# A change to a kernel

A Trainium2 kernel in raw Bass. Each change is traced through the code before it is run; then its result is given, and at the end why.

## The inputs

The reference program's inputs, by name, type and shape:

~~~text
x: float32 [64, 64, 128]
ctx_1024: float32 [64, 64, 128]
g_xattn: float32 [1]
g_ffn: float32 [1]
L0_xattn_ln1_g: float32 [128]
L0_xattn_ln1_b: float32 [128]
L0_xattn_ln2_g: float32 [128]
L0_xattn_ln2_b: float32 [128]
L0_xattn_Wq: float32 [128, 128]
L0_xattn_Wk: float32 [128, 128]
L0_xattn_Wv: float32 [128, 128]
L0_xattn_Wfc: float32 [128, 128]
L0_ffn_Wg: float32 [128, 8]
L0_ffn_Ws1: float32 [128, 256]
L0_ffn_Ws3: float32 [128, 256]
L0_ffn_Ws2: float32 [256, 128]
L0_ffn_We1: float32 [8, 128, 256]
L0_ffn_We3: float32 [8, 128, 256]
L0_ffn_We2: float32 [8, 256, 128]
~~~

## The kernel

This version passes the check below. Parts that the changes do not touch are left out, as marked.

~~~python
from contextlib import ExitStack
import concourse.bass as bass
from concourse import mybir
ALU = mybir.AluOpType
ACT = mybir.ActivationFunctionType
AX_X = mybir.AxisListType.X
F32 = mybir.dt.float32
F32R = mybir.dt.float32r
I32 = mybir.dt.int32
P = 128
EPS = 1e-5
def gated_attention_and_experts(nc, x, ctx_in, g_xattn, g_ffn, ln1_g, ln1_b, ln2_g, ln2_b,
                                wq, wk, wv, wfc, wg, ws1, ws3, ws2, we1, we3, we2, out, w_dram):
    B, L, D = x.shape
    E, _, F = we1.shape
    HEADS = 16
    HD = D // HEADS
    SCALE = float(HD) ** -0.5
    NT = B * L // P
    HG = HEADS // 2
    CG = HG * HD
    NE = E + 1
    FH = F // P
    CH = 4
    NC = NT // CH
    CT = CH * P
    UP = 2 * F
    EW = UP + FH * D
    WALL = NE * EW
    WSL = 2 * P
    SPLITS = WALL // WSL
    WS_FROM = NT - 1 - SPLITS
    T = B * L
# ... lines 34 to 48 stand in the diff
    assert B % 2 == 0 and L == 64 and D == P and WALL % WSL == 0 and 0 < WS_FROM < 6 and T % ROWS == 0 and NT == 32
# ... lines 50 to 63 stand in the diff
        xT_hi = sb("xT_hi", [P, NC, CT], F32R)
        xT_lo = sb("xT_lo", [P, NC, CT], F32R)
        wq_sb = sb("wq_sb", [P, D])
# ... lines 67 to 74 left out
        ident = sb("ident", [P, P])
        head_ab = sb("head_ab", [P, 2, HG])
        head_mask = sb("head_mask", [P, HG])
        stats = sb("stats", [P, 2, 6])
        mv = sb("mv", [P, 2, 2, 2])
# ... lines 80 to 82 left out
        rstd_b = sb("rstd_b", [P, 2, 2])
        scale_in = sb("scale_in", [P, 2, 2])
        minus_half = sb("minus_half", [P, 2])
        eps = sb("eps", [P, 2])
        norm = sb("norm", [P, 2, 2, D])
# ... lines 88 to 100 left out
        mv2 = sb("mv2", [P, 2, 2])
        xT_f32 = sb("xT_f32", [P, 2, D])
        order = sb("order", [P, E])
        top1 = sb("top1", [P, NT])
# ... lines 105 to 111 stand in the diff
        place = sb("place", [P, E * GT])
        carry = sb("carry", [P, NG + 1, E])
# ... lines 114 to 147 stand in the diff
        p_x2_turn = ps[:, 6, 0:D]
        p_x2_late = ps[:, 7, 0:D]
        p_q = ps[:, 1, 0:P]
# ... lines 151 to 157 left out
        p_totals = ps[:, 7, 2 * D + 64:2 * D + 64 + E]
        p_logit = ps[:, 7, 2 * D:2 * D + NT * E].rearrange("p (t e) -> p t e", e=E)
        x_in = [sem(f"x_in{i}") for i in range(4)]
        c_in = [sem(f"c_in{i}") for i in range(4)]
# ... lines 162 to 201 left out
        xT_f32_ready = sem("xT_f32_ready")
        xn2_ready = sem("xn2_ready")
        xn2_turned = sem("xn2_turned")
        xT_lo_ready = sem("xT_lo_ready")
        w_hi_ready = sem("w_hi_ready")
        w_split = sem("w_split")
        logits_ready = sem("logits_ready")
        gate_exp = sem("gate_exp")
        route = sem("route")
        g_ready = sem("g_ready")
# ... lines 212 to 218 stand in the diff
        rows_zero = sem("rows_zero")
        tables_ready = sem("tables_ready")
        table_step = sem("table_step")
# ... lines 222 to 225 left out
        slots_ready = sem("slots_ready")
        scattered = sem("scattered")
        wbuf_in = [sem(f"wbuf{i}_in") for i in range(WBUF)]
        xrows_in = [sem(f"xrows{i}_in") for i in range(XBUF)]
        rows_turned = sem("rows_turned")
        rows_hi = sem("rows_hi")
        rows_lo = sem("rows_lo")
        low_done = sem("low_done")
        yT_ready = sem("yT_ready")
# ... lines 235 to 240 stand in the diff
        block = stack.enter_context(nc.Block())
        FIRST, LAST = -3, NT + 5
# ... lines 243 to 253 left out
        def within(i):
            return not isinstance(i, int) or 0 <= i < NT
        def reused(i, n=2):
# ... lines 257 to 266 stand in the diff
        def w_down(n, low, f):
# ... lines 268 to 274 stand in the diff
        def splits(t):
            return not isinstance(t, int) or WS_FROM <= t < WS_FROM + SPLITS
# ... lines 277 to 295 stand in the diff
                    sp.wait_ge(w_in, 64)
            blocks = xs.rearrange("(n p r) d -> n p (r d)", p=P, r=ZROWS)
            def load_slice(j):
                if j >= RING:
                    sp.wait_ge(w_split, j - RING + 1)
                e, part = divmod(j, 3)
                if part < 2:
                    src = ((we1, we3)[part][e] if e < E else (ws1, ws3)[part])
                    to = w_raw[:, j % RING, :]
                else:
                    src = (we2[e] if e < E else ws2).rearrange("(h f) d -> f h d", f=P)
# ... lines 307 to 351 stand in the diff
                sp.dma_start(ot[:, o, :], x_sb[:, o, :]).then_inc(out_done, 16)
            sp.wait_ge(out_done, 16 * NC)
        @block.gpsimd
        def _(pool):
            pool.memset(ident[:, :], 0.0).then_inc(ident_zero, 1)
# ... lines 357 to 364 left out
            pool.affine_select(out=head_ab[:, :, :], in_=head_ab[:, :, :], compare_op=ALU.is_ge, fill=0.0,
                               base=HD - 1, pattern=[[CG, 2], [HD, HG]], channel_multiplier=-1).then_inc(mask_step, 1)
            pool.wait_ge(mask_step, 3)
            pool.tensor_tensor(head_mask[:, :], head_ab[:, 0, :], head_ab[:, 1, :], ALU.add).then_inc(mask_ready, 1)
            pool.wait_ge(mask_ready, 1)
            pool.iota(order[:, :], [[-1, E]], base=E, channel_multiplier=0,
                      allow_small_or_imprecise_dtypes=True).then_inc(consts_ready, 1)
            pool.memset(minus_half[:, :], -0.5)
            pool.memset(eps[:, :], EPS).then_inc(scale_step, 1)
# ... lines 374 to 385 stand in the diff
                                   pattern=[[-1, P]], channel_multiplier=1)
                pool.affine_select(out=earlier[:, :, :], in_=earlier[:, :, :], compare_op=ALU.is_ge, fill=0.0, base=-1,
                                   pattern=[[1, E], [-1, E]], channel_multiplier=0)
                for n, t in begins.items():
# ... lines 390 to 398 stand in the diff
                    pool.wait_ge(rows_zero, 16 * (XALL // (P * ZROWS)))
                for k in range(2):
                    pool.indirect_dma_start(out=xs, out_offset=bass.IndirectOffsetOnAxis(pos[:, k, i:i + 1], 0),
                                            in_=c_sb[:, i, :], in_offset=None).then_inc(scattered, 16)
            def variance_late(i, b):
                pool.wait_ge(aggr2_done, i + 1)
                pool.tensor_tensor(var_b_eps[:, 1:2], mv2[:, b, 1:2], eps[:, 0:1], ALU.add).then_inc(var2_done, 1)
# ... lines 406 to 411 left out
            def step(t, b):
# ... lines 413 to 460 left out
                if splits(t):
                    pool.wait_ge(w_hi_ready, t - WS_FROM + 1)
                    s = w_slice(t)
                    pool.tensor_tensor(w_lo[:, s], w_raw[:, (t - WS_FROM) % RING, :], w_hi[:, s].bitcast(F32),
                                       ALU.subtract).then_inc(w_split, 1)
                i = t - 3
                if isinstance(t, int) and t >= NT and within(i):
                    variance_late(i, m)
# ... lines 469 to 504 stand in the diff
                act.dma_start(t[:, :], src).then_inc(w_in, 16)
            for k, src in enumerate((ln1_g, ln1_b, ln2_g, ln2_b)):
# ... lines 507 to 512 left out
            def gate_exponentials(g):
                t0, t1 = GROUPS[g]
                if g > 0:
                    act.wait_ge(pos_ready, g)
                act.wait_ge(logits_ready, t1)
                act.activation(by_tile(gate_tmp[:, 0, 0:(t1 - t0) * E]), p_logit[:, t0:t1, :], ACT.Exp,
                               scale=-1.0).then_inc(gate_exp, 1)
# ... lines 520 to 587 left out
            def silu(n):
                for f in range(FH):
                    act.wait_ge(g_ready, n * FH + f + 1)
                    if n > 0:
                        act.wait_ge(h_done, (n - 1) * FH + f + 1)
                    else:
                        act.wait_ge(o_ready, NT)
                    act.activation(act_g[:, f, :], ps[:, up_bank(f, 0), :], ACT.Silu).then_inc(silu_done, 1)
            def high(n):
                for f in range(FH):
                    act.wait_ge(h_done, n * FH + f + 1)
                    if n >= 2:
# ... lines 600 to 607 stand in the diff
                if n >= 2:
                    act.wait_ge(y_turned, n - 1)
                act.activation(yT[:, n % 2, :], ps[:, 4 + n % 2, :], ACT.Copy).then_inc(yT_ready, 1)
            def unit(n):
# ... lines 612 to 626 stand in the diff
            dve.wait_ge(v_static, 1)
# ... lines 628 to 630 left out
            def then(instruction):
                count[0] += 1
                instruction.then_inc(route, 1)
                dve.wait_ge(route, count[0])
            def routing(g, part):
# ... lines 636 to 649 left out
                if part == 0:
                    if g == 0:
                        then(dve.tensor_scalar(gate3[:, :], gate[:, 1:2], 1.0 / 3.0, None, ALU.mult))
                        dve.wait_ge(tables_ready, 1)
                        dve.wait_ge(consts_ready, 2)
                    dve.wait_ge(gate_exp, g + 1)
                    then(dve.tensor_scalar(gt, gt, 1.0, None, ALU.add))
                    then(dve.reciprocal(gt, gt))
                    then(dve.tensor_reduce(top1[:, tiles], gt, AX_X, ALU.max))
# ... lines 659 to 664 stand in the diff
                    pick(gt2, top2[:, tiles], pick2)
                if part == 4:
# ... lines 667 to 673 left out
            def places(g):
                t0, t1 = GROUPS[g]
                tiles, m = slice(t0, t1), t1 - t0
                pick1, pick2, key = (by_tile(gate_tmp[:, k, 0:m * E]) for k in (2, 3, 4))
                at = place[:, 0:E * m].rearrange("p (e t) -> p e t", e=E)
                dve.wait_ge(ranked, g + 1)
                then(dve.tensor_tensor(at, p_rank[:, 0:E * m].rearrange("p (e t) -> p e t", e=E),
                                       region[:, :].unsqueeze(2).broadcast_to([P, E, m]), ALU.add))
                at = place[:, 0:E * m].rearrange("p (e t) -> p t e", e=E)
                then(dve.tensor_tensor(key, at, pick1, ALU.mult))
                then(dve.tensor_reduce(rank[:, tiles], key, AX_X, ALU.add))
                dve.tensor_copy(pos[:, 0, tiles], rank[:, tiles])
                then(dve.tensor_tensor(key, at, pick2, ALU.mult))
                then(dve.tensor_reduce(share[:, tiles], key, AX_X, ALU.add))
                dve.tensor_copy(pos[:, 1, tiles], share[:, tiles]).then_inc(pos_ready, 1)
            def shares():
# ... lines 690 to 722 stand in the diff
            def step(t, b):
# ... lines 724 to 753 left out
                if within(i):
                    dve.bn_stats(stats2[:, :], x_sb[:, i, :]).then_inc(stats2_done, 1)
                i = t + 3
                if within(i):
                    for k in range(4):
# ... lines 759 to 765 stand in the diff
                i = t - 4
                if within(i):
                    if within(t + 2):
# ... lines 769 to 781 stand in the diff
                                             op0=ALU.mult, op1=ALU.add).then_inc(x2_ready, 1)
# ... lines 783 to 800 left out
                if within(i):
# ... lines 802 to 804 left out
                    for s in range(2):
                        r = slice(L * s, L * s + L)
                        last = dve.tensor_tensor(
# ... lines 808 to 810 left out
                    last.then_inc(attn_ready, 1)
            def hidden(n):
                for f in range(FH):
# ... lines 814 to 879 stand in the diff
            combine()
        @block.tensor
        def _(pe):
            pe.wait_ge(consts_ready, 1)
            pe.wait_ge(w_in, 64)
            def count_before(g):
                t0, t1 = GROUPS[g]
                m = (t1 - t0) * E
                pe.wait_ge(counted, g + 1)
                pe.matmul(p_rank[:, 0:m], not_before[:, :], chosen[:, 0:m], start=True, stop=False)
                pe.matmul(p_rank[:, 0:m], ones[:, :], so_far[:, 0:m], start=False, stop=False)
                pe.matmul(p_rank[:, 0:m].rearrange("p (e t) -> p e t", e=E), ones[:, :],
                          carry[:, g, :].unsqueeze(2).broadcast_to([P, E, t1 - t0]), start=False,
                          stop=True).then_inc(ranked, 1)
            def step(t, b):
# ... lines 895 to 914 left out
                if within(t):
                    for g in range(2):
                        for s in range(2):
                            c = slice(CG * g, CG * g + CG)
                            o = slice(L * s, L * s + L)
                            last = pe.matmul(ps[o, 2 + g, :], qT[c, b, o],
                                             k_mask[c, b, s, :, :].rearrange("p h k -> p (h k)"), start=True, stop=True)
                    last.then_inc(s_ready, 1)
                if within(t - 3) or within(t - 6):
                    pe.wait_ge(x2_ready, min(t - 2, NT) if isinstance(t, int) else t - 2)
                i = t - 6
                if within(i):
                    pe.wait_ge(xT_f32_ready, i + 1)
                    pe.matmul(p_logit[:, i, :], xT_f32[:, b, :], wg_raw[:, :], start=True,
                              stop=True).then_inc(logits_ready, 1)
                i = t + 1
                if within(i):
# ... lines 932 to 970 left out
                if within(i):
                    pe.wait_ge(xn2_ready, i + 1)
                    if not within(t + 1) and reused(i, 1):
# ... lines 974 to 980 stand in the diff
                    pe.wait_ge(probT_done, i * 2 + 2)
                    if reused(i, 1):
                        pe.wait_ge(attn_ready, i)
                    for hp in range(NHP):
                        last = pe.matmul(p_o[:, hp, :, :].rearrange("p b v -> p (b v)"), probT[:, m, hp, :],
                                         v_mov[:, m, hp, :, :].rearrange("p b v -> p (b v)"), start=True, stop=True)
                    last.then_inc(o_ready, 1)
            def up_half(n, f):
                c = x_chunk(n)
                for which, done in ((1, u_ready), (0, g_ready)):
                    if n > 0:
                        pe.wait_ge(h_done if which else silu_done, (n - 1) * FH + f + 1)
                    o = ps[:, up_bank(f, which), :]
                    pe.matmul(o, w_up(n, False, which, f), xT_hi[:, c, :], start=True, stop=False)
# ... lines 995 to 1014 stand in the diff
                    hi = h_hi[:, m, f, :]
                    pe.matmul(o, w_down(n, False, f), hi, start=f == 0, stop=False)
                    pe.matmul(o, w_down(n, True, f), hi, start=False, stop=False)
# ... lines 1018 to 1031 stand in the diff
                if n == 0:
                    pe.wait_ge(xT_f32_ready, NT - 3)
                else:
                    pe.wait_ge(y_taken, n)
                for k in range(CH):
                    last = pe.transpose(ps[:, 6, k * P:(k + 1) * P], yT[:, n % 2, k * P:(k + 1) * P], ident[:, :])
                last.then_inc(y_turned, 1)
            def first():
                pe.wait_ge(xT_f32_ready, NT - 4)
                up_half(0, 1)
            def unit(n):
                if n == TAIL_UNIT + 1:
# ... lines 1044 to 1051 stand in the diff
                down(n)
                if n >= TURN_FROM:
                    turn_sums(n - 1)
            attention_steps(step, first, unit)
            expert_units(unit)
            turn_sums(UNITS - 1)
_INS = ['x', 'ctx_1024', 'g_xattn', 'g_ffn', 'L0_xattn_ln1_g', 'L0_xattn_ln1_b', 'L0_xattn_ln2_g', 'L0_xattn_ln2_b',
        'L0_xattn_Wq', 'L0_xattn_Wk', 'L0_xattn_Wv', 'L0_xattn_Wfc', 'L0_ffn_Wg', 'L0_ffn_Ws1', 'L0_ffn_Ws3',
        'L0_ffn_Ws2', 'L0_ffn_We1', 'L0_ffn_We3', 'L0_ffn_We2']
_OUTS = [((64, 64, 128), 'float32')]
# ... lines 1062 to 1078 left out
    got = tuple(r.results[0][f"out_{i}_dram"] for i in range(len(_OUTS)))
    return got[0]
~~~

## The check

Each version is built for the chip and then run in the instruction-level simulator with its race detector on. The run must end, and the outputs must be finite and agree with the reference within bounds. A version can fail by a data race, a semaphore race, a deadlock, NaN or inf, wrong values, a read of memory that it has not written, or a refusal by the build. The simulator fills memory that was never written with NaN and refuses most reads of bytes that still belong to an earlier tile.

## Change 1, to the kernel above

~~~diff
--- before.py
+++ after.py
@@ -34,15 +34,19 @@
     ROWS = CT
     SLOTS = (2 * T + E * (ROWS - 1)) // ROWS
     JMAX = T // ROWS
-    XROWS = (E - 1) * T + SLOTS * ROWS
-    ZROWS = 16
+    DYN = SLOTS - E
+    XROWS = (E - 1) * T + (DYN + 1) * ROWS
+    XW = D + 2
+    ZROWS = 8
+    YROWS = 2 * T + P * ZROWS
     XALL = -(-XROWS // (P * ZROWS)) * P * ZROWS
     WBUF = 3
     RING = 6
     XBUF = 4
     SHARED = NC
+    BEFORE = 6
     UNITS = SHARED + SLOTS
-    GROUPS = [(0, 16), (16, 24), (24, 32)]
+    GROUPS = [(0, 8), (8, 16), (16, 24), (24, 28), (28, 32)]
     NG = len(GROUPS)
     VW = 2 * HD + 2
     NHP = HEADS // 2
@@ -50,14 +54,15 @@
     xt = x.rearrange("(t b) l d -> (b l) t d", b=2)
     ct = ctx_in.rearrange("(t b) l d -> (b l) t d", b=2)
     ot = out.rearrange("(t b) l d -> (b l) t d", b=2)
-    xs = nc.dram_tensor("expert_rows", (XALL, D), F32).ap()
+    xs = nc.dram_tensor("expert_rows", (XALL, XW), F32).ap()
+    ys = nc.dram_tensor("token_sums", (YROWS, D), F32).ap()
     with ExitStack() as stack:
         def sb(name, shape, dt=F32):
             return stack.enter_context(nc.sbuf_tensor(name, shape, dt))
         def sem(name):
             return stack.enter_context(nc.semaphore(name))
         x_sb = sb("x_sb", [P, NT, D])
-        c_sb = sb("c_sb", [P, NT, D])
+        c_sb = sb("c_sb", [P, NT, XW])
         w_raw = sb("w_raw", [P, RING, WSL])
         w_hi = sb("w_hi", [P, WALL], F32R)
         w_lo = sb("w_lo", [P, WALL], F32R)
@@ -105,7 +110,7 @@
         top2 = sb("top2", [P, NT])
         rank = sb("rank", [P, NT])
         share = sb("share", [P, NT])
-        GT = 16
+        GT = max(z - a for a, z in GROUPS)
         gate_tmp = sb("gate_tmp", [P, 5, GT * E])
         chosen = sb("chosen", [P, E * GT])
         so_far = sb("so_far", [P, E * GT])
@@ -114,34 +119,38 @@
         pos = sb("pos", [P, 2, NT], I32)
         ones = sb("ones", [P, P])
         not_before = sb("not_before", [P, P])
-        begins = {n: sb(f"begins{n}", [P, E * n]) for n in (8, 16)}
+        zeros = sb("zeros", [P, ZROWS * XW])
+        begins = {n: sb(f"begins{n}", [P, E * n]) for n in (4, 8)}
         region = sb("region", [P, E])
-        steps512 = sb("steps512", [P, JMAX])
+        steps512 = sb("steps512", [P, JMAX - 1])
         earlier = sb("earlier", [P, E, E])
-        slot_id = sb("slot_id", [P, SLOTS])
-        slot_less = sb("slot_less", [P, SLOTS])
-        cmp_j = sb("cmp_j", [P, E, JMAX])
+        slot_id = sb("slot_id", [P, DYN])
+        slot_less = sb("slot_less", [P, DYN])
+        cmp_j = sb("cmp_j", [P, E, JMAX - 1])
         cmp_e = sb("cmp_e", [P, E, E])
-        cmp_s = sb("cmp_s", [P, SLOTS, E])
+        cmp_s = sb("cmp_s", [P, DYN, E])
         n_slots = sb("n_slots", [P, E])
         slot_from = sb("slot_from", [P, E])
-        slot_e = sb("slot_e", [P, SLOTS])
-        slot_c = sb("slot_c", [P, SLOTS])
-        slot_w = sb("slot_w", [P, SLOTS], I32)
-        slot_row = sb("slot_row", [P, SLOTS], I32)
+        slot_e = sb("slot_e", [P, DYN])
+        slot_c = sb("slot_c", [P, DYN])
+        slot_at = sb("slot_at", [P, DYN])
+        slot_w = sb("slot_w", [P, DYN], I32)
+        slot_row = sb("slot_row", [P, DYN], I32)
+        second = sb("second", [P, 2, CH])
+        y_at = sb("y_at", [P, SLOTS, CH], I32)
         wbuf_hi = sb("wbuf_hi", [P, WBUF, EW], F32R)
         wbuf_lo = sb("wbuf_lo", [P, WBUF, EW], F32R)
         h = prob[:, :, :, :].rearrange("p b h k -> p (b h k)")[:, 0:FH * CT].rearrange("p (f q) -> p f q", f=FH)
         yrows = prob[:, :, :, :].rearrange("p b h k -> p (b h k)")[:, FH * CT:2 * FH * CT].rearrange("p (m q) -> p m q", m=2)
         act_g = probT[:, :, :, :].rearrange("p b h q -> p (b h q)")[:, 0:FH * CT].rearrange("p (f q) -> p f q", f=FH)
         yT = k_mask[:, :, :, :, :].rearrange("p b s h k -> p (b s h k)")[:, 0:2 * CT].rearrange("p (m q) -> p m q", m=2)
-        xrows = c_sb[:, 0:XBUF * CH, :].rearrange("p (m k) d -> p m (k d)", m=XBUF)
+        xrows = c_sb[:, 0:XBUF * CH, :].rearrange("p (m k) d -> p m k d", m=XBUF)
+        got1 = c_sb[:, :, :].rearrange("p t d -> p (t d)")[:, 0:NT * D].rearrange("p (t d) -> p t d", d=D)
         got2 = xT_lo[:, :, :].bitcast(F32).rearrange("p c (k d) -> p (c k) d", d=D)
         h_hi = sb("h_hi", [P, 2, FH, CT], F32R)
         h_lo = sb("h_lo", [P, 2, FH, CT], F32R)
         def by_tile(v):
             return v.rearrange("p (t e) -> p t e", e=E)
-        zeros = h_lo[:, :, :, :].bitcast(F32).rearrange("p m f q -> p (m f q)")
         ps = stack.enter_context(nc.psum_tensor("ps", [P, 8, 512], F32))
         p_in = ps[:, 0, 0:2 * D].rearrange("p (a d) -> p a d", a=2)
         p_x2 = ps[:, 0, 2 * D:3 * D]
@@ -212,7 +221,6 @@
         u_ready = sem("u_ready")
         h_done = sem("h_done")
         h_hi_done = sem("h_hi_done")
-        h_lo_done = sem("h_lo_done")
         y_ready = sem("y_ready")
         silu_done = sem("silu_done")
         zeros_set = sem("zeros_set")
@@ -235,6 +243,9 @@
         y_turned = sem("y_turned")
         y_taken = sem("y_taken")
         ys_stored = [sem(f"ys{i}_stored") for i in range(2)]
+        second_found = sem("second_found")
+        scaled = sem("scaled")
+        shares_ready = sem("shares_ready")
         got = [sem(f"got{c}") for c in range(NC)]
         first_added = sem("first_added")
         result_ready = sem("result_ready")
@@ -257,10 +268,16 @@
             return not isinstance(i, int) or i >= n
         def up_bank(f, which):
             return 2 * (1 - f) + which
+        def slot_of(n):
+            return n - BEFORE if BEFORE <= n < BEFORE + SLOTS else None
+        def chunk_of(n):
+            return n if n < BEFORE else n - SLOTS
         def w_of(n, low):
-            if n < SHARED:
-                return (w_lo if low else w_hi)[:, E * EW:NE * EW]
-            return (wbuf_lo if low else wbuf_hi)[:, (n - SHARED) % WBUF, :]
+            s = slot_of(n)
+            if s is not None and s >= E:
+                return (wbuf_lo if low else wbuf_hi)[:, (s - E) % WBUF, :]
+            e = E if s is None else s
+            return (w_lo if low else w_hi)[:, e * EW:(e + 1) * EW]
         def w_up(n, low, which, f):
             at = which * F + f * P
             return w_of(n, low)[:, at:at + P]
@@ -268,7 +285,7 @@
             at = UP + f * D
             return w_of(n, low)[:, at:at + D]
         def x_chunk(n):
-            return n if n < SHARED else (n - SHARED) % 2
+            return chunk_of(n) if slot_of(n) is None else slot_of(n) % 2
         def xT_tile(t, i):
             flat = t[:, :, :].rearrange("p c t -> p (c t)")
             return flat[:, i * P:(i + 1) * P] if isinstance(i, int) else flat[:, bass.ts(i, P)]
@@ -277,19 +294,24 @@
         def w_slice(t):
             t = t - WS_FROM
             return slice(t * WSL, (t + 1) * WSL) if isinstance(t, int) else bass.ts(t, WSL)
-        GATE_STEP = [22, 30, None]
-        COUNT_STEP = [24, 32, None]
-        RANK_STEP = [25, 33, None]
+        GATE_STEP = [14, 22, 30, 34, None]
+        COUNT_STEP = [16, 24, 32, 36, None]
+        RANK_STEP = [17, 25, 33, 37, None]
         TAIL_UNIT = 4
         TURN_FROM = 1
         SLOT_AHEAD = 2
+        def scatter_tiles(t):
+            if 18 <= t < NT:
+                return range(t - 18, t - 17)
+            return {NT: [14], NT + 1: [15], NT + 2: [16, 17], NT + 3: [18, 19], NT + 4: [20, 21],
+                    NT + 5: [22, 23]}.get(t, [])
         def x2_bank(t):
             return p_x2 if t <= NT else p_x2_turn if t == NT + 1 else p_x2_late
         IN_FROM = [0, 4, 8, 20]
         @block.sync
         def _(sp):
             for k, (i0, i1) in enumerate(zip(IN_FROM, IN_FROM[1:] + [NT])):
-                sp.dma_start(c_sb[:, i0:i1, :], ct[:, i0:i1, :]).then_inc(c_in[k], 16)
+                sp.dma_start(c_sb[:, i0:i1, 0:D], ct[:, i0:i1, :]).then_inc(c_in[k], 16)
                 sp.dma_start(x_sb[:, i0:i1, :], xt[:, i0:i1, :]).then_inc(x_in[k], 16)
                 if k == 0:
                     sp.wait_ge(small_in, 16 * 7)
@@ -307,45 +329,49 @@
                     to = w_raw[:, j % RING, :].rearrange("p (h d) -> p h d", h=FH)
                 sp.dma_start(to, src).then_inc(w_slice_in[j % RING], 16)
             def clear_rows(n):
-                sp.dma_start(blocks[n], zeros).then_inc(rows_zero, 16)
+                sp.dma_start(blocks[n], zeros[:, :]).then_inc(rows_zero, 16)
             for j in range(SPLITS):
                 load_slice(j)
                 if j == RING - 1:
-                    sp.wait_ge(zeros_set, 1)
-                    for n in range(RING):
-                        clear_rows(n)
-                if RING <= j < XALL // (P * ZROWS):
-                    clear_rows(j)
-            def rows_of(table, s):
-                at = sp.value_load(slot_row[0:1, s:s + 1], min_val=0, max_val=XROWS - ROWS)
-                return table[bass.ds(at, ROWS), :].rearrange("(p r) d -> p (r d)", p=P)
+                    sp.wait_ge(zeros_set, 2)
+                if j >= RING:
+                    for n in range(4 * (j - RING), 4 * (j - RING) + 4):
+                        if n < XALL // (P * ZROWS):
+                            clear_rows(n)
             def load_rows(s):
+                at = s * T if s < E else sp.value_load(slot_row[0:1, s - E:s - E + 1], min_val=0, max_val=XROWS - ROWS)
                 if s >= XBUF:
-                    sp.wait_ge(rows_turned, s - XBUF + 1)
-                sp.dma_start(xrows[:, s % XBUF, :], rows_of(xs, s)).then_inc(xrows_in[s % XBUF], 16)
+                    sp.wait_ge(rows_lo, s - XBUF + 1)
+                rows = xs[at:at + ROWS, :] if s < E else xs[bass.ds(at, ROWS), :]
+                sp.dma_start(xrows[:, s % XBUF, :, :].rearrange("p k d -> p (k d)"),
+                             rows.rearrange("(p r) d -> p (r d)", p=P)).then_inc(xrows_in[s % XBUF], 16)
             def load_weights(s):
-                if s >= WBUF:
-                    sp.wait_ge(y_ready, SHARED + s - WBUF + 1)
-                e = sp.value_load(slot_w[0:1, s:s + 1], min_val=0, max_val=(E - 1) * EW)
+                b = (s - E) % WBUF
+                e = sp.value_load(slot_w[0:1, s - E:s - E + 1], min_val=0, max_val=(E - 1) * EW)
+                if s - E >= WBUF:
+                    sp.wait_ge(y_ready, BEFORE + s - WBUF + 1)
                 for to, of in ((wbuf_hi, w_hi), (wbuf_lo, w_lo)):
-                    sp.dma_start(to[:, s % WBUF, :].bitcast(F32),
-                                 of[:, bass.ds(e, EW)].bitcast(F32)).then_inc(wbuf_in[s % WBUF], 16)
-            def store_sums(s):
-                sp.wait_ge(y_taken, SHARED + s + 1)
-                sp.dma_start(rows_of(xs, s), yrows[:, s % 2, :]).then_inc(ys_stored[s % 2], 16)
+                    sp.dma_start(to[:, b, :].bitcast(F32), of[:, bass.ds(e, EW)].bitcast(F32)).then_inc(wbuf_in[b], 16)
+            sp.wait_ge(w_split, SPLITS)
             sp.wait_ge(slots_ready, 1)
-            sp.wait_ge(w_split, SPLITS)
-            for s in range(WBUF):
+            for s in range(E, E + WBUF):
                 load_weights(s)
             sp.wait_ge(scattered, 16 * 2 * NT)
-            for s in range(XBUF):
+            for s in range(XBUF + 2):
                 load_rows(s)
             for s in range(SLOTS):
-                if s + WBUF < SLOTS:
+                if s + XBUF + 2 < SLOTS:
+                    load_rows(s + XBUF + 2)
+                if E + WBUF <= s + WBUF < SLOTS:
                     load_weights(s + WBUF)
-                if s + XBUF < SLOTS:
-                    load_rows(s + XBUF)
-                store_sums(s)
+            for m in range(2):
+                sp.wait_ge(ys_stored[m], 64 * ((SLOTS + 1 - m) // 2))
+            sp.wait_ge(y_ready, UNITS)
+            for c in range(NC):
+                for k, to in enumerate((got1, got2)):
+                    at = k * T + c * CT
+                    sp.dma_start(to[:, c * CH:(c + 1) * CH, :].rearrange("p t d -> p (t d)"),
+                                 ys[at:at + CT, :].rearrange("(p r) d -> p (r d)", p=P)).then_inc(got[c], 16)
             for c in range(NC):
                 o = slice(c * CH, (c + 1) * CH)
                 sp.wait_ge(result_ready, c + 1)
@@ -374,12 +400,17 @@
             pool.wait_ge(scale_step, 1)
             SC = 6
             def tables():
-                pool.memset(zeros, 0.0).then_inc(zeros_set, 1)
+                pool.memset(zeros[:, :], 0.0).then_inc(zeros_set, 1)
+                pool.wait_ge(zeros_set, 1)
+                pool.iota(zeros[:, :].rearrange("p (r d) -> p r d", d=XW)[:, :, D], [[1, ZROWS]], base=T,
+                          channel_multiplier=ZROWS, allow_small_or_imprecise_dtypes=True).then_inc(zeros_set, 1)
+                pool.iota(c_sb[:, :, D].rearrange("p (c k) -> p c k", k=CH), [[CT, NC], [1, CH]], base=0,
+                          channel_multiplier=CH, allow_small_or_imprecise_dtypes=True)
                 pool.memset(ones[:, :], 1.0)
                 pool.memset(not_before[:, :], -1.0)
                 pool.memset(earlier[:, :, :], 1.0)
-                pool.memset(begins[8][:, :], 1.0)
-                pool.memset(begins[16][:, :], 1.0)
+                for b in begins.values():
+                    pool.memset(b[:, :], 1.0)
                 pool.memset(carry[:, 0, :], 0.0).then_inc(table_step, 1)
                 pool.wait_ge(table_step, 1)
                 pool.affine_select(out=not_before[:, :], in_=not_before[:, :], compare_op=ALU.is_ge, fill=0.0, base=0,
@@ -390,9 +421,9 @@
                     pool.memset(t[:, :].rearrange("p (e t) -> p e t", e=E)[:, :, 0:1], 0.0)
                 exact = dict(channel_multiplier=0, allow_small_or_imprecise_dtypes=True)
                 pool.iota(region[:, :], [[T, E]], base=0, **exact)
-                pool.iota(steps512[:, :], [[ROWS, JMAX]], base=0, **exact)
-                pool.iota(slot_id[:, :], [[1, SLOTS]], base=0, **exact)
-                pool.iota(slot_less[:, :], [[1, SLOTS]], base=-JMAX, **exact).then_inc(tables_ready, 1)
+                pool.iota(steps512[:, :], [[ROWS, JMAX - 1]], base=ROWS, **exact)
+                pool.iota(slot_id[:, :], [[1, DYN]], base=0, **exact)
+                pool.iota(slot_less[:, :], [[1, DYN]], base=1 - JMAX, **exact).then_inc(tables_ready, 1)
             def scatter(i):
                 pool.wait_ge(pos_ready, 1 + [i < z for _, z in GROUPS].index(True))
                 if i == 0:
@@ -469,36 +500,26 @@
                     scale_late(i, m)
                 if t == 0:
                     tables()
-                if 26 <= t < 38 and t - 26 < 12:
-                    scatter(t - 26)
-            def low(n):
-                for f in range(FH):
-                    pool.wait_ge(h_hi_done, n * FH + f + 1)
-                    pool.tensor_tensor(h_lo[:, n % 2, f, :], h[:, f, :], h_hi[:, n % 2, f, :].bitcast(F32),
-                                       ALU.subtract).then_inc(h_lo_done, 1)
+                for i in scatter_tiles(t):
+                    scatter(i)
+            def scatter_sums(n):
+                s = slot_of(n)
+                pool.wait_ge(y_taken, n + 1)
+                for k in range(CH):
+                    pool.indirect_dma_start(out=ys, out_offset=bass.IndirectOffsetOnAxis(y_at[:, s, k:k + 1], 0),
+                                            in_=yrows[:, s % 2, k * D:(k + 1) * D], in_offset=None).then_inc(
+                                                ys_stored[s % 2], 16)
             def unit(n):
-                if n == 0:
-                    for i in range(12, 16):
+                if n == TAIL_UNIT:
+                    for i in range(24, 28):
                         scatter(i)
-                if n == 1:
-                    for i in range(16, 24):
+                if n == TAIL_UNIT + 1:
+                    for i in range(28, 32):
                         scatter(i)
-                if n == TAIL_UNIT:
-                    for i in range(24, 32):
-                        scatter(i)
-                if SHARED <= n + 1 < UNITS:
-                    low(n + 1)
-            def gather():
-                for m in range(2):
-                    pool.wait_ge(ys_stored[m], 16 * ((SLOTS + 1 - m) // 2))
-                for i in range(NT):
-                    for k, to in enumerate((c_sb, got2)):
-                        pool.indirect_dma_start(out=to[:, i, :], out_offset=None, in_=xs,
-                                                in_offset=bass.IndirectOffsetOnAxis(pos[:, k, i:i + 1], 0)).then_inc(
-                                                    got[i // CH], 16)
+                if n >= TURN_FROM and slot_of(n - 1) is not None:
+                    scatter_sums(n - 1)
             attention_steps(step, lambda: None, unit)
             expert_units(unit)
-            gather()
         @block.scalar
         def _(act):
             for t, src in ((wq_sb, wq), (wk_sb, wk), (wv_sb, wv), (wfc_sb, wfc)):
@@ -600,8 +621,8 @@
                         act.wait_ge(y_ready, n - 1)
                     act.activation(h_hi[:, n % 2, f, :], h[:, f, :], ACT.Copy).then_inc(h_hi_done, 1)
             def high_rows(n):
-                act.wait_ge(rows_turned, n - SHARED + 1)
-                act.wait_ge(g_ready, (x_chunk(n) + 1 if n < SHARED + 2 else n - 1) * FH)
+                act.wait_ge(rows_turned, slot_of(n) + 1)
+                act.wait_ge(g_ready, (x_chunk(n) + 1 if slot_of(n) < 2 else n - 1) * FH)
                 act.activation(xT_hi[:, x_chunk(n), :], ps[:, 7, :], ACT.Copy).then_inc(rows_hi, 1)
             def take_sums(n):
                 act.wait_ge(y_ready, n + 1)
@@ -612,15 +633,24 @@
                 if n == 0:
                     high(0)
                 if n == TAIL_UNIT:
-                    gate_exponentials(2)
+                    gate_exponentials(NG - 1)
                 if n + 1 < UNITS:
                     silu(n + 1)
-                    if SHARED <= n + SLOT_AHEAD < UNITS:
+                    if slot_of(n + SLOT_AHEAD) is not None:
                         high_rows(n + SLOT_AHEAD)
                     high(n + 1)
                 take_sums(n)
+            def scale_sums():
+                for c in range(NC):
+                    act.wait_ge(got[c], 16 * 2)
+                    if c == 0:
+                        act.wait_ge(shares_ready, 1)
+                    for i in range(c * CH, (c + 1) * CH):
+                        last = act.activation(got1[:, i, :], got1[:, i, :], ACT.Copy, scale=top1[:, i:i + 1])
+                    last.then_inc(scaled, 1)
             attention_steps(step, lambda: silu(0), unit)
             expert_units(unit)
+            scale_sums()
         @block.vector
         def _(dve):
             dve.memset(v_mov[:, :, :, :, :], 0.0).then_inc(v_static, 1)
@@ -659,6 +689,7 @@
                 if part == 1:
                     pick(gt, top1[:, tiles], pick1)
                 if part == 2:
+                    dve.tensor_scalar(c_sb[:, tiles, D + 1], rank[:, tiles], -1.0, float(E + 1), ALU.mult, ALU.add)
                     then(dve.scalar_tensor_tensor(out=gt2, in0=pick1, scalar=-4.0, in1=gt, op0=ALU.mult, op1=ALU.add))
                     then(dve.tensor_reduce(top2[:, tiles], gt2, AX_X, ALU.max))
                 if part == 3:
@@ -690,33 +721,33 @@
                 then(dve.tensor_tensor(share[:, :], top1[:, :], top2[:, :], ALU.add))
                 then(dve.reciprocal(share[:, :], share[:, :]))
                 then(dve.tensor_scalar(share[:, :], share[:, :], gate3[:, 0:1], None, ALU.mult))
-                then(dve.tensor_tensor(top1[:, :], top1[:, :], share[:, :], ALU.mult))
-                then(dve.tensor_tensor(top2[:, :], top2[:, :], share[:, :], ALU.mult))
+                dve.tensor_tensor(top1[:, :], top1[:, :], share[:, :], ALU.mult)
+                dve.tensor_tensor(top2[:, :], top2[:, :], share[:, :], ALU.mult).then_inc(shares_ready, 1)
             def slot_table():
                 def over(v, shape, axis):
                     return v.unsqueeze(axis).broadcast_to(shape)
                 dve.wait_ge(totals_ready, 1)
-                then(dve.tensor_tensor(cmp_j[:, :, :], over(p_totals, [P, E, JMAX], 2),
-                                       over(steps512[:, :], [P, E, JMAX], 1), ALU.is_gt))
+                then(dve.tensor_tensor(cmp_j[:, :, :], over(p_totals, [P, E, JMAX - 1], 2),
+                                       over(steps512[:, :], [P, E, JMAX - 1], 1), ALU.is_gt))
                 then(dve.tensor_reduce(n_slots[:, :], cmp_j[:, :, :], AX_X, ALU.add))
                 then(dve.tensor_tensor(cmp_e[:, :, :], earlier[:, :, :], over(n_slots[:, :], [P, E, E], 1), ALU.mult))
                 then(dve.tensor_reduce(slot_from[:, :], cmp_e[:, :, :], AX_X, ALU.add))
-                start = over(slot_from[:, :], [P, SLOTS, E], 1)
-                then(dve.tensor_tensor(cmp_s[:, :, :], over(slot_id[:, :], [P, SLOTS, E], 2), start, ALU.is_ge))
+                start = over(slot_from[:, :], [P, DYN, E], 1)
+                then(dve.tensor_tensor(cmp_s[:, :, :], over(slot_id[:, :], [P, DYN, E], 2), start, ALU.is_ge))
                 then(dve.tensor_reduce(slot_e[:, :], cmp_s[:, :, :], AX_X, ALU.add))
                 then(dve.tensor_tensor(cmp_s[:, :, :], cmp_s[:, :, :], start, ALU.mult))
                 then(dve.tensor_reduce(slot_c[:, :], cmp_s[:, :, :], AX_X, ALU.max))
                 then(dve.tensor_scalar(slot_w[:, :], slot_e[:, :], -1.0, float(EW), ALU.add, ALU.mult))
-                then(dve.scalar_tensor_tensor(out=slot_e[:, :], in0=slot_e[:, :], scalar=float(JMAX),
+                then(dve.scalar_tensor_tensor(out=slot_at[:, :], in0=slot_e[:, :], scalar=float(JMAX),
                                               in1=slot_less[:, :], op0=ALU.mult, op1=ALU.add))
-                then(dve.tensor_tensor(slot_e[:, :], slot_e[:, :], slot_c[:, :], ALU.subtract))
-                dve.tensor_scalar(slot_row[:, :], slot_e[:, :], float(ROWS), None, ALU.mult).then_inc(slots_ready, 1)
+                then(dve.tensor_tensor(slot_at[:, :], slot_at[:, :], slot_c[:, :], ALU.subtract))
+                dve.tensor_scalar(slot_row[:, :], slot_at[:, :], float(ROWS), None, ALU.mult).then_inc(slots_ready, 1)
             def normalise(i, b):
                 if within(i):
                     dve.wait_ge(scale_ready, i + 1)
                     if reused(i):
                         dve.wait_ge(norm_turned, i - 1)
-                    dve.tensor_scalar(norm[:, b, 0, :], c_sb[:, i, :], mv[:, b, 0, 0:1], scale_in[:, b, 0:1],
+                    dve.tensor_scalar(norm[:, b, 0, :], c_sb[:, i, 0:D], mv[:, b, 0, 0:1], scale_in[:, b, 0:1],
                                       ALU.subtract, ALU.mult)
                     dve.tensor_scalar(norm[:, b, 1, :], x_sb[:, i, :], mv[:, b, 1, 0:1], scale_in[:, b, 1:2],
                                       ALU.subtract, ALU.mult).then_inc(norm_ready, 1)
@@ -759,7 +790,7 @@
                         if isinstance(i, int) and i == IN_FROM[k]:
                             dve.wait_ge(c_in[k], 16)
                             dve.wait_ge(x_in[k], 16)
-                    dve.bn_stats(stats[:, 0, :], c_sb[:, i, :])
+                    dve.bn_stats(stats[:, 0, :], c_sb[:, i, 0:D])
                     dve.bn_stats(stats[:, 1, :], x_sb[:, i, :]).then_inc(stats_done, 1)
                 if not norm_first:
                     normalise(t + 2, b)
@@ -769,13 +800,14 @@
                         dve.wait_ge(scale_ready, t + 3)
                     else:
                         dve.wait_ge(tail_step, i - (NT - 6) + 1)
-                    dve.tensor_scalar(c_sb[:, i, :], x_sb[:, i, :], mv2[:, b, 0:1], rstd_b[:, b, 1:2], ALU.subtract,
+                    dve.tensor_scalar(c_sb[:, i, 0:D], x_sb[:, i, :], mv2[:, b, 0:1], rstd_b[:, b, 1:2], ALU.subtract,
                                       ALU.mult).then_inc(xn2_ready, 1)
                 i = t - 2
                 if within(i):
                     dve.wait_ge(fc_ready, i + 1)
-                    if t in RANK_STEP:
-                        places(RANK_STEP.index(t))
+                if t in RANK_STEP:
+                    places(RANK_STEP.index(t))
+                if within(i):
                     if isinstance(i, int) and i == 0:
                         dve.wait_ge(gate_ready, 1)
                     dve.scalar_tensor_tensor(out=x_sb[:, i, :], in0=p_out, scalar=gate[:, 0:1], in1=x_sb[:, i, :],
@@ -814,66 +846,68 @@
                     dve.wait_ge(u_ready, n * FH + f + 1)
                     dve.wait_ge(silu_done, n * FH + f + 1)
                     if n > 0:
-                        if n - 1 < SHARED:
-                            dve.wait_ge(low_done, (n - 1) * FH + f + 1)
-                        else:
-                            dve.wait_ge(h_lo_done, (n - 1 - SHARED) * FH + f + 1)
+                        dve.wait_ge(low_done, (n - 1) * FH + f + 1)
                     dve.tensor_tensor(h[:, f, :], ps[:, up_bank(f, 1), :], act_g[:, f, :], ALU.mult).then_inc(h_done, 1)
-                if n < SHARED:
-                    for f in range(FH):
-                        dve.wait_ge(h_hi_done, n * FH + f + 1)
-                        if n >= 2:
-                            dve.wait_ge(y_ready, n - 1)
-                        elif n == 0:
-                            dve.wait_ge(rows_zero, 16 * (XALL // (P * ZROWS)))
-                        dve.tensor_tensor(h_lo[:, n % 2, f, :], h[:, f, :], h_hi[:, n % 2, f, :].bitcast(F32),
-                                          ALU.subtract).then_inc(low_done, 1)
+                for f in range(FH):
+                    dve.wait_ge(h_hi_done, n * FH + f + 1)
+                    if n >= 2:
+                        dve.wait_ge(y_ready, n - 1)
+                    dve.tensor_tensor(h_lo[:, n % 2, f, :], h[:, f, :], h_hi[:, n % 2, f, :].bitcast(F32),
+                                      ALU.subtract).then_inc(low_done, 1)
             def low_rows(n):
-                dve.wait_ge(rows_hi, n - SHARED + 1)
+                s = slot_of(n)
+                dve.wait_ge(xrows_in[s % XBUF], 16 * (s // XBUF + 1))
+                if s >= 2:
+                    dve.wait_ge(rows_lo, s - 1)
+                dve.tensor_scalar(second[:, s % 2, :], xrows[:, s % XBUF, :, D + 1],
+                                  float(s + 1) if s < E else slot_e[:, s - E:s - E + 1], float(T),
+                                  ALU.not_equal, ALU.mult).then_inc(second_found, 1)
+                dve.wait_ge(rows_hi, s + 1)
                 c = x_chunk(n)
-                dve.tensor_tensor(xT_lo[:, c, :], ps[:, 7, :], xT_hi[:, c, :].bitcast(F32),
-                                  ALU.subtract).then_inc(rows_lo, 1)
+                dve.tensor_tensor(xT_lo[:, c, :], ps[:, 7, :], xT_hi[:, c, :].bitcast(F32), ALU.subtract)
+                dve.wait_ge(second_found, s + 1)
+                dve.tensor_tensor(y_at[:, s, :], second[:, s % 2, :], xrows[:, s % XBUF, :, D],
+                                  ALU.add).then_inc(rows_lo, 1)
             def add_sums(n):
                 dve.wait_ge(y_turned, n + 1)
-                if n < SHARED:
-                    o = slice(n * CH, (n + 1) * CH)
-                    to = x_sb[:, o, :].rearrange("p t d -> p (t d)")
+                s = slot_of(n)
+                if s is None:
+                    c = chunk_of(n)
+                    to = x_sb[:, c * CH:(c + 1) * CH, :].rearrange("p t d -> p (t d)")
                     dve.scalar_tensor_tensor(out=to, in0=ps[:, 6, :], scalar=gate3[:, 0:1], in1=to, op0=ALU.mult,
                                              op1=ALU.add).then_inc(y_taken, 1)
                 else:
-                    m = (n - SHARED) % 2
-                    if n - SHARED >= 2:
-                        dve.wait_ge(ys_stored[m], 16 * ((n - SHARED) // 2))
-                    dve.tensor_copy(yrows[:, m, :], ps[:, 6, :]).then_inc(y_taken, 1)
+                    if s >= 2:
+                        dve.wait_ge(ys_stored[s % 2], 64 * (s // 2))
+                    dve.tensor_copy(yrows[:, s % 2, :], ps[:, 6, :]).then_inc(y_taken, 1)
             def unit(n):
                 if n == TAIL_UNIT:
                     for part in range(5):
-                        routing(2, part)
+                        routing(NG - 1, part)
                 if n == TAIL_UNIT + 1:
-                    places(2)
+                    places(NG - 1)
                     slot_table()
-                if n == SHARED:
+                if n == BEFORE:
                     shares()
+                if slot_of(n + SLOT_AHEAD) is not None:
+                    low_rows(n + SLOT_AHEAD)
                 if n + 1 < UNITS:
-                    if SHARED <= n + SLOT_AHEAD < UNITS:
-                        low_rows(n + SLOT_AHEAD)
                     hidden(n + 1)
                 if n >= TURN_FROM:
                     add_sums(n - 1)
             def combine():
                 for c in range(NC):
-                    dve.wait_ge(got[c], 16 * 2 * CH)
+                    dve.wait_ge(got[c], 16 * 2)
                     if c == 0:
-                        dve.wait_ge(y_taken, SHARED)
+                        dve.wait_ge(y_taken, UNITS)
                     for i in range(c * CH, (c + 1) * CH):
-                        last = dve.scalar_tensor_tensor(out=x_sb[:, i, :], in0=c_sb[:, i, :], scalar=top1[:, i:i + 1],
+                        last = dve.scalar_tensor_tensor(out=x_sb[:, i, :], in0=got2[:, i, :], scalar=top2[:, i:i + 1],
                                                         in1=x_sb[:, i, :], op0=ALU.mult, op1=ALU.add)
                     last.then_inc(first_added, 1)
                     dve.wait_ge(first_added, c + 1)
-                    for i in range(c * CH, (c + 1) * CH):
-                        last = dve.scalar_tensor_tensor(out=x_sb[:, i, :], in0=got2[:, i, :], scalar=top2[:, i:i + 1],
-                                                        in1=x_sb[:, i, :], op0=ALU.mult, op1=ALU.add)
-                    last.then_inc(result_ready, 1)
+                    dve.wait_ge(scaled, c + 1)
+                    o = slice(c * CH, (c + 1) * CH)
+                    dve.tensor_tensor(x_sb[:, o, :], x_sb[:, o, :], got1[:, o, :], ALU.add).then_inc(result_ready, 1)
             attention_steps(step, lambda: hidden(0), unit)
             expert_units(unit)
             add_sums(UNITS - 1)
@@ -974,7 +1008,7 @@
                         pe.wait_ge(xT_f32_ready, i)
                     if isinstance(t, int) and t == NT + 1:
                         pe.wait_ge(attn_ready, NT)
-                    pe.transpose(x2_bank(t), c_sb[:, i, :], ident[:, :]).then_inc(xn2_turned, 1)
+                    pe.transpose(x2_bank(t), c_sb[:, i, 0:D], ident[:, :]).then_inc(xn2_turned, 1)
                 i = t - 1
                 if within(i):
                     pe.wait_ge(v_out, i + 1)
@@ -995,20 +1029,19 @@
                     pe.matmul(o, w_up(n, False, which, f), xT_lo[:, c, :], start=False, stop=False)
                     pe.matmul(o, w_up(n, True, which, f), xT_hi[:, c, :], start=False, stop=True).then_inc(done, 1)
             def up(n):
-                if n < SHARED:
-                    pe.wait_ge(xT_lo_ready, (n + 1) * CH)
+                s = slot_of(n)
+                if s is None:
+                    pe.wait_ge(xT_lo_ready, (chunk_of(n) + 1) * CH)
                 else:
-                    pe.wait_ge(rows_lo, n - SHARED + 1)
-                    pe.wait_ge(wbuf_in[(n - SHARED) % WBUF], 32 * ((n - SHARED) // WBUF + 1))
+                    pe.wait_ge(rows_lo, s + 1)
+                    if s >= E:
+                        pe.wait_ge(wbuf_in[(s - E) % WBUF], 32 * ((s - E) // WBUF + 1))
                 for f in range(FH):
                     up_half(n, f)
             def down(n):
                 m = n % 2
                 for f in range(FH):
-                    if n < SHARED:
-                        pe.wait_ge(low_done, n * FH + f + 1)
-                    else:
-                        pe.wait_ge(h_lo_done, (n - SHARED) * FH + f + 1)
+                    pe.wait_ge(low_done, n * FH + f + 1)
                     if f == 0 and n >= 2:
                         pe.wait_ge(yT_ready, n - 1)
                     o = ps[:, 4 + m, :]
@@ -1018,14 +1051,14 @@
                     last = pe.matmul(o, w_down(n, False, f), h_lo[:, m, f, :], start=False, stop=f == FH - 1)
                 last.then_inc(y_ready, 1)
             def turn_rows(n):
-                s = n - SHARED
+                s = slot_of(n)
                 pe.wait_ge(xrows_in[s % XBUF], 16 * (s // XBUF + 1))
                 if s > 0:
                     pe.wait_ge(rows_lo, s)
                 else:
                     pe.wait_ge(slots_ready, 1)
                 for k in range(CH):
-                    last = pe.transpose(ps[:, 7, k * P:(k + 1) * P], xrows[:, s % XBUF, k * D:(k + 1) * D], ident[:, :])
+                    last = pe.transpose(ps[:, 7, k * P:(k + 1) * P], xrows[:, s % XBUF, k, 0:D], ident[:, :])
                 last.then_inc(rows_turned, 1)
             def turn_sums(n):
                 pe.wait_ge(yT_ready, n + 1)
@@ -1044,8 +1077,8 @@
                     pe.wait_ge(gate_exp, NG)
                     pe.wait_ge(counted, NG)
                     pe.matmul(p_totals, ones[:, :], carry[:, NG, :], start=True, stop=True).then_inc(totals_ready, 1)
-                    count_before(2)
-                if SHARED <= n + SLOT_AHEAD < UNITS:
+                    count_before(NG - 1)
+                if slot_of(n + SLOT_AHEAD) is not None:
                     turn_rows(n + SLOT_AHEAD)
                 if n + 1 < UNITS:
                     up(n + 1)
~~~

### Trace

1. Inventory, in the diff's order.
 - Constants: DYN, XW, YROWS and BEFORE are new. ZROWS goes from 16 to 8. There are five GROUPS instead of three.
 - DRAM: `expert_rows` rows widen to XW, and `token_sums` (`ys`) is new.
 - SBUF: `c_sb` widens, `zeros` becomes its own tensor, and `GT`, `begins` and the slot tables are resized. `slot_at`, `second` and `y_at` are new, `xrows` is reshaped, and `got1` is a view of `c_sb`.
 - Semaphores: `h_lo_done` goes; `second_found`, `scaled` and `shares_ready` come.
 - Unit order: `slot_of`, `chunk_of`, `w_of`, `x_chunk`, the step lists and `scatter_tiles`.
 - SP: clears, row and weight loads, final loads of `ys`. Row stores removed.
 - Pool: two iotas, new scatter timing, `scatter_sums`. `low` and `gather` removed.
 - ACT: `high_rows` bounds, `gate_exponentials(NG - 1)`, `scale_sums`.
 - DVE: marker column D+1, a 15-entry slot table, `low_rows` computing `y_at`, `add_sums`, `combine`.
 - PE: operands cut to 0:D, `up`, `down`, `turn_rows`, and the unit condition.

2. Sizes. T = 4096, NT = 32, CT = ROWS = 512, NC = 8. The up/down slicing (`divmod(j, 3)`, WSL = 256) fits F = 256, FH = 2, EW = 768. The assertion on WS_FROM fits E = 8: SPLITS = 27, WS_FROM = 4. Then SLOTS = 12280 // 512 = 23, DYN = 15, XROWS = 28672 + 16*512 = 36864, XALL = 36864 (36 blocks of 1024), YROWS = 9216 and UNITS = 31. Are 15 dynamic slots enough? With k nonempty experts, the sum of ceilings is at most 15 + k, and less k this leaves 15. Enough.

3. Slot table. `slot_at` = (e+1)*8 + id + 1 - 8 - start = 8e + 1 + (id - start), times 512. The first dynamic slot of an expert is at offset 512, and its static slot reads `s * T`. The largest case is e = 7, id = 14, start 0: 71*512 = 36352, exactly `XROWS - ROWS`. In bounds. `slot_e` stays e+1 because the row sum now goes to `slot_at`; `low_rows` needs that. Closed.

4. Clears. For j = 6..14 the loop issues n = 0..35, all 36 blocks, and `rows_zero` reaches 576. `load_slice(14)` waits for `w_split` 9, which Pool gives at step 12; the first scatter is at step 18. `zeros_set` reaches 2 only after the memset, a self-wait and the iota. No cycle here.

5. Token ids. The iota into `c_sb[:, :, D]` gives 512c + k + 4p, and the final load of `ys` with "(p r) d" puts row 512c + 4p + r into tile 4c + r. They agree. Pads carry T + 8p + r and marker 0, so `y_at` falls in 8192..9215, inside YROWS. DVE waits for `tables_ready` before routing, and the scatters wait for `pos_ready`, so column D precedes the scatter's read. Column D+1 is written from `rank`; what `pick` leaves in `rank` stands in left-out lines.

6. Pad rows of `ys`. Can two scatters in flight name the same pad row? Slots s and s+2 are ordered by `dve.wait_ge(ys_stored[s % 2], 64 * (s // 2))`. Slots s and s+1 use different semaphores. If experts e and e+1 both have between 513 and 1023 rows, their adjacent dynamic slots both sit at offset 512 and share pad ids near 1023. Nothing orders those two DRAM writes. This possible race depends on the routing counts, and it arises only once slot units run.

7. Scatter coverage. t = 18..31 gives tiles 0..13, 32 gives 14, 33 gives 15, and 34..37 give 16..23. Unit 4 gives 24..27, and unit 5 (`n == TAIL_UNIT + 1`) gives 28..31. All 32 tiles are scattered, but the last four only in Pool's unit 5, after `pos_ready` reaches 5.

8. The unit order is the main change. `slot_of(n)` is n - 6 for 6 <= n < 29, so slot 0 is unit 6. Before, slot 0 was unit SHARED = 8, and its rows were turned in unit 6. Now PE tests `if slot_of(n + SLOT_AHEAD) is not None: turn_rows(n + SLOT_AHEAD)` with SLOT_AHEAD = 2.
 - n = 3: slot_of(5) is None.
 - n = 4: slot_of(6) = 0, so `turn_rows(6)` is issued in unit 4.
 - n = 5: slot_of(7) = 1.
 Are slot 0's rows obtainable before PE has left unit 4?

9. Following the waits from PE's unit 4:
 - `turn_rows(6)` executes `pe.wait_ge(xrows_in[0], 16)`, then `pe.wait_ge(slots_ready, 1)`.
 - `xrows_in[0]` is incremented only by SP's `load_rows`, first by `load_rows(0)`, behind `sp.wait_ge(slots_ready, 1)` and `sp.wait_ge(scattered, 16 * 2 * NT)` = 1024.
 - `slots_ready` comes from `slot_table()`, called in DVE's `if n == TAIL_UNIT + 1`, i.e. unit 5, after `dve.wait_ge(totals_ready, 1)`.
 - `totals_ready` is incremented by PE's `p_totals` matmul, under PE's `if n == TAIL_UNIT + 1`, also unit 5.
 - `scattered` can reach only 28*32 = 896 until Pool's unit 5, which needs `pos_ready` 5. That needs `places(4)` in DVE's unit 5, which needs `ranked` 5 from PE's `count_before(4)`, again in PE's unit 5.
 PE stands in unit 4 on a semaphore whose chain begins with PE instructions in unit 5. PE's waits run in its instruction stream, so the later matmuls cannot be reached. This is a closed cycle.

10. Could DVE or another writer break the cycle? DVE's unit 4 runs `routing(4, ...)`, then `low_rows(6)`, whose first wait is `xrows_in[0]` at 16. DVE's `places(4)` and `slot_table()` are in its unit 5, so DVE blocks on its own as well: a second cycle through the same semaphore. ACT's `high_rows(6)` in unit 4 waits for `rows_turned` 1, behind PE. No other printed line increments `xrows_in`. `attention_steps` and `expert_units` are left out, but one body per n with h buffers by n % 2 and counts such as `(n - 1) * FH` require ascending order.

11. Remaining places. `ys_stored` totals are 64*12 and 64*11, matching 12 even and 11 odd slots. `got[c]` gets two DMAs, 32. `got1` is overwritten only after `y_ready` UNITS, which follows every `rows_lo`. SP waits for `y_ready` at BEFORE + s - WBUF + 1 before reusing a weight buffer, which matches the unit of slot s - WBUF. `scale_sums` waits for `shares_ready`, set in DVE's unit 6. These close. The SBUF total cannot be formed; growth is about 4 KiB for `zeros`, less what shrinks.

12. Ranking. The cycle of steps 9 and 10 holds for every input and schedule and is met at unit 4, before any slot's sums exist. The pad-row race of step 6 needs particular counts and slot units that never run. The forecast is a deadlock: PE and DVE wait in unit 4 for slot 0's rows, while the ranking, totals and last scatters that produce them stand in unit 5. BEFORE = 6 with SLOT_AHEAD = 2 places slot 0's preparation one unit too early.

Verdict before the run: it deadlocks (chance of passing: 3 in 100).

### Result

The version failed with a data race.

~~~text
PsumBankConflict: PSUM bank conflict (core 0): Activation READ(ps) and the earlier PE WRITE(ps) both use PSUM bank 7, partitions 0-31, and nothing orders them: the earlier instruction is PE instruction #1058 and engine Activation is only synchronized with PE instructions through #1056.
Prior Instruction I-7439 :  PE Matmult wait:S[xT_f32_ready]>=29 out=[dt.float32@ps_set+3584:[[4096, 128], [1, 128]]] in=[dt.float32@ident_set:[[128, 128], [1, 128]], dt.float32@c_sb_set+3770:[[4160, 128], [1, 128]]] start_tensor_calc=True stop_tensor_calc=True is_transpose=True tile_size=(128, 128) tile_position=(0, 0)  update:S[xn2_turned]++1
Current Instruction I-3079 : ACT Activation wait:S[logits_ready]>=28 out=[dt.float32@gate_tmp_set:[[320, 128], [1, 32]]] in=[dt.float32@ps_set+4032:[[4096, 128], [1, 32]], 0, -1, 0] func=ActivationFunctionType.Exp  update:S[gate_exp]++1
~~~

## Trying a fix

The PE write is the transpose of tile 29 (3770 / 130) to column 3584, the start of bank 7. It belongs to step 34, where `x2_bank` first returns `p_x2_late`, and waits for `xT_f32_ready` 29. The ACT read is the exponential of group (24, 28), waiting for `logits_ready` 28; its column 4032 lies in `p_logit`, also bank 7. Neither wait covers the other access, and ACT is synchronized only through PE #1056, not #1058. The new groups with `GATE_STEP` 34 brought this read into the tail; before, tiles 24 to 31 were gated in `TAIL_UNIT`. `RANK_STEP` 37 likewise loses the `fc_ready` wait. A repair must keep group reads out of those steps, so one last group is safer than separate guards. Steps 9, 10 and 6 of the trace also need mending: slot 0 one unit later, and ordered pad-row scatters.

~~~diff
--- before.py
+++ after.py
@@ -45,7 +45,7 @@
     XBUF = 4
     SHARED = NC
-    BEFORE = 6
+    BEFORE = 7
     UNITS = SHARED + SLOTS
-    GROUPS = [(0, 8), (8, 16), (16, 24), (24, 28), (28, 32)]
+    GROUPS = [(0, 8), (8, 16), (16, 24), (24, 32)]
     NG = len(GROUPS)
     VW = 2 * HD + 2
@@ -295,7 +295,7 @@
             t = t - WS_FROM
             return slice(t * WSL, (t + 1) * WSL) if isinstance(t, int) else bass.ts(t, WSL)
-        GATE_STEP = [14, 22, 30, 34, None]
-        COUNT_STEP = [16, 24, 32, 36, None]
-        RANK_STEP = [17, 25, 33, 37, None]
+        GATE_STEP = [14, 22, 30, None]
+        COUNT_STEP = [16, 24, 32, None]
+        RANK_STEP = [17, 25, 33, None]
         TAIL_UNIT = 4
         TURN_FROM = 1
@@ -506,4 +506,6 @@
                 s = slot_of(n)
                 pool.wait_ge(y_taken, n + 1)
+                if s > 0:
+                    pool.wait_ge(ys_stored[(s - 1) % 2], 64 * ((s - 1) // 2 + 1))
                 for k in range(CH):
                     pool.indirect_dma_start(out=ys, out_offset=bass.IndirectOffsetOnAxis(y_at[:, s, k:k + 1], 0),
~~~

Tiles 24 to 31 are again gated in unit 4 and ranked in unit 5, so the reported read leaves step 34. With `BEFORE = 7`, `turn_rows(7)` stands in PE's unit 5 behind the totals and ranking; the last slot is unit 29, leaving unit 30 to scatter it. Scatters run slot by slot, so pad rows cannot race. The slot phase has not yet run: an unseen race, a wrong count or a left-out dependency on the unit order is the remaining risk. Chance of passing: 66 in 100.

The patched version passed the check.

The pass confirms that merging the last two groups removes the reported conflict, and that this combination ends cleanly; it was not run on a chip. "A repair must keep group reads out of those steps" is false: a PE wait for `gate_exp` 4 before tile 29's transpose would also order the reported pair, and ACT had needed PE only through #1056, which comes before that transpose. PE's logit matmuls write the same bank and would need an order too. The patch gives up the 4-tile groups, delays slot 0 by a unit, and serializes all slots' scatters, even those without shared rows. The `BEFORE` and `ys_stored` hunks were not tested alone.

## Why change 1 failed

The PSUM page of the Trainium skill gives the deciding rule: two engines must be kept apart by bank and quadrant, even when their columns are disjoint.

Previously `GATE_STEP = [22, 30, None]` kept in-step exponentials at t <= NT, where `x2_bank` gives bank 0, and the last exponential waited for all 32 logits. What orders earlier logit matmuls against the exponentials is not printed.

A chip would be exposed too: by that page, a PE write overlapping an ACT read in one bank and quadrant raises `PSUM_COLLISION` and can corrupt the read. Whether the two overlap in time is not run.

The trace in hindsight. The forecast was wrong. No step visited bank 7. Step 1 listed "the step lists" without tracing them, and step 7 used steps 32 to 37 only for scatter tiles. Putting 34 from `GATE_STEP` beside `return p_x2 if t <= NT else p_x2_turn if t == NT + 1 else p_x2_late` would have shown ACT and PE in one bank.

Step 12 ranks the cycle first, but "is met at unit 4" comes after step 34's exponential, in ACT's stream, because unit 4's exponential waits for `pos_ready` 4, and the routing behind that count waits for step 34's `gate_exp` 4. Where PE's unit 4 stands against the tail steps is decided by `attention_steps` and `expert_units`, which are left out; the run shows only that the conflict was reported first.

The cycle of steps 8 to 10 follows from the printed waits if the left-out loops run the units in ascending order, though it was not run. The patched version lacks it: with `BEFORE = 7`, slot 0 is turned in unit 5, after the totals and `count_before`.

Step 6 is sound but too narrow: static slots 0 and 1 with fewer than 512 rows each would share pad ids as well. The patched version keeps the shared rows and makes each slot's scatters wait for those of the slot before, which covers both cases.

To carry over. When a change moves a PSUM reader into a pipeline's tail steps, evaluate every step-dependent bank choice at the new step. Then look for a wait, direct or through other engines, that orders the reader against each other engine's access to the same quadrant of that bank, even at disjoint columns.
